# A change to a kernel

A Trainium2 kernel in raw Bass. Each change is traced through the code before it is run; then its result is given, and at the end why.

## The inputs

From the reference program:

~~~python
kernel_name = 'mk_early_fusion_embed_d4_tok_img768_r4_b00562'
~~~

The reference program's inputs, by name, type and shape:

~~~text
x: float32 [16, 3, 84, 84]
x_txt: int32 [16, 77]
L0_tok_conv_w: float32 [192, 3, 16, 16]
L0_tok_conv_b: float32 [192]
L0_tok_pos_table: float32 [1024, 192]
L0_txt_token_embeddings: float32 [50257, 192]
L0_attn_position_embeds: float32 [511, 192]
L0_attn_Wq: float32 [4, 48, 192]
L0_attn_Wk: float32 [4, 48, 192]
L0_attn_bk: float32 [768]
L0_attn_Wv: float32 [4, 48, 48]
L0_attn_bv: float32 [192]
L0_attn_r_kernel: float32 [192, 12, 64]
L0_attn_r_w_bias: float32 [12, 64]
L0_attn_r_r_bias: float32 [12, 64]
L0_attn_Wo: float32 [192, 192]
L0_attn_bo: float32 [192]
L0_attn_gamma: float32 [192]
L0_attn_beta: float32 [192]
L0_ffn_slots: float32 [64, 192]
L0_ffn_scale: float32 [64]
L0_ffn_fc1_weight: float32 [64, 192, 768]
L0_ffn_fc1_bias: float32 [64, 768]
L0_ffn_fc2_weight: float32 [64, 768, 192]
L0_ffn_fc2_bias: float32 [64, 192]
L0_ffn_norm_weight: float32 [192]
L1_attn_ln1_g: float32 [192]
L1_attn_ln1_b: float32 [192]
L1_attn_in_proj_w: float32 [192, 768]
L1_attn_conv_w: float32 [384, 4]
L1_attn_conv_b: float32 [384]
L1_attn_out_proj_w: float32 [384, 192]
L1_attn_ln2_g: float32 [192]
L1_attn_ln2_b: float32 [192]
L1_attn_qkv_w: float32 [192, 576]
L1_attn_qkv_b: float32 [576]
L1_attn_attn_proj_w: float32 [192, 192]
L1_attn_attn_proj_b: float32 [192]
L1_attn_ln3_g: float32 [192]
L1_attn_ln3_b: float32 [192]
L1_attn_ffn1_w: float32 [192, 768]
L1_attn_ffn1_b: float32 [768]
L1_attn_ffn2_w: float32 [768, 192]
L1_attn_ffn2_b: float32 [192]
L1_ffn_router_w: float32 [8, 192]
L1_ffn_w1: float32 [8, 512, 192]
L1_ffn_w2: float32 [8, 192, 512]
L2_attn_w_q: float32 [192, 768]
L2_attn_w_k: float32 [192, 768]
L2_attn_w_v: float32 [192, 768]
L2_attn_w_o: float32 [768, 192]
L2_attn_b_o: float32 [192]
L2_ffn_in_weight: float32 [768, 192]
L2_ffn_in_bias: float32 [768]
L2_ffn_out_weight: float32 [768, 192]
L3_attn_W_qkv: float32 [192, 576]
L3_attn_b_qkv: float32 [576]
L3_ffn_router_w: float32 [8, 192]
L3_ffn_w1: float32 [8, 192, 768]
L3_ffn_b1: float32 [8, 768]
L3_ffn_w2: float32 [8, 768, 192]
L3_ffn_b2: float32 [8, 192]
~~~

## The kernel

This version passes the check below. Parts that the changes do not touch are left out, as marked.

~~~python
from contextlib import ExitStack, contextmanager
import numpy as np
import concourse.bass as bass
from concourse import mybir
F32 = mybir.dt.float32
I32 = mybir.dt.int32
ACT = mybir.ActivationFunctionType
ALU = mybir.AluOpType
AX = mybir.AxisListType
NB = 16
T = 102
NPATCH = 25
D = 192
KD = 96
GB = 4
NG = NB // GB
TG = GB * T
HEADS = 12
HPU = 3
UPB = HEADS // HPU
TU = HPU * T
FF = 768
FT = FF // 128
NSLOT = 64
NE = 8
I1 = 512
INNER = 384
CT3 = INNER // 128
KCONV = 4
RING = 4
# ... lines 31 to 33 left out
EPS = 1e-5
# ... lines 35 to 37 left out
W1_LOADS = 6 + 8 + 8
W2_LOADS = 8 + 7
SBANKS, TBANKS, OBANKS, XBANKS, FBANKS = (0, 1), (2, 3), (4, 5), (6, 7), (2, 3, 6, 7)
class Count:
# ... lines 42 to 46 left out
        self.turns_of_banks = {}
    def now(self, name):
        n = self.total.get(name, 0) + self.turn.get(name, 0)
        per = self.per.get(name, 0)
        return n + self.i * per if self.i is not None and per else n
    def one(self, name, by=1):
        self.turn[name] = self.turn.get(name, 0) + by
        return by
    def take(self, name, by=1):
        self.one(name, by)
        return self.now(name)
    def bank(self, banks):
# ... lines 59 to 64 stand in the diff
        self.turn, self.per, self.turns_of_banks = {}, {}, {}
        self.i = None
    @contextmanager
    def loop(self, engine, times):
        self._settle(1)
        key = (self.who, self.loops)
        self.loops += 1
        self.per = dict(self.notes.get(key, {}))
        with engine.Fori(0, times) as i:
            self.i = i
            yield i
            self.notes[key] = dict(self.turn)
        self._settle(times)
def build(nc, t, out, scratch, flat, notes):
    ctx = ExitStack()
    with ctx:
        def sb(name, shape, dt=F32):
            return ctx.enter_context(nc.sbuf_tensor(name, shape, dt))
        sem = {}
# ... lines 84 to 86 left out
        H = sb("H", [T, NB, D])
        XN = sb("XN", [T, GB, D])
        X1 = sb("X1", [T, GB, D])
        XT = sb("XT", [KD, 2, TG])
# ... lines 91 to 97 left out
        HT = sb("HT", [128, FT, TG])
        W1 = [sb(f"W1_{r}", [KD, 2, FF]) for r in range(RING)]
        W2 = [sb(f"W2_{r}", [128, FT, D]) for r in range(RING)]
# ... lines 101 to 106 stand in the diff
        LG4, CW, DW = per_slot(PT[0]), per_slot(PB[1]), per_slot(PT[1])
# ... lines 108 to 124 left out
        LG = sb("LG", [T, NB, NE])
# ... lines 126 to 145 left out
        wq0, wk0, wv0 = a0(KD, 2, 384), a0(KD, 2, 384), a0(KD, 2, KD)
# ... lines 147 to 149 left out
        bv0, bo0, gamma0, beta0 = a0(T, D), a0(T, D), a0(T, D), a0(T, D)
        QR = a0(128, 6, TG)
        PR = a0(T, HEADS, NREL)
        POS = [a0(T, HEADS, T) for _ in range(2)]
# ... lines 154 to 159 left out
        fb1 = sb("fb1", [128, NSLOT, FT])
        fb2 = sb("fb2", [KD, 2, NSLOT])
        a1 = area()
        XALL = a1(KD, 2, NB * T)
        win1, wout1 = a1(KD, 2, 2 * INNER), a1(128, CT3, D)
        cw1, cb1 = a1(128, CT3, KCONV), a1(128, CT3)
        g1 = a1(KD, 3, 2)
        b1 = a1(KD, 3, 2)
        wqkv1, wqk1 = a1(KD, 2, 3 * D), a1(KD, 2, 2 * 384)
        bqk1, bv1 = a1(128, 6), a1(T, D)
        wp1, bp1 = a1(KD, 2, D), a1(T, D)
        wf1, bf1, wf2, bf2 = a1(KD, 2, FF), a1(128, FT), a1(128, FT, D), a1(T, D)
# ... lines 172 to 174 left out
        wq2, wk2, wv2 = a2(KD, 2, FF), a2(KD, 2, FF), a2(KD, 2, FF)
        wo2, bo2 = a2(128, 6, D), a2(T, D)
        wi2, bi2, wu2 = a2(KD, 2, FF), a2(128, FT), a2(128, FT, D)
        wqkv3, bqk3, bv3 = a2(KD, 2, 3 * D), a2(KD, 4), a2(T, D)
        decay = a2(T, T)
        rt3, bb1, bb2 = a2(KD, 2, NE), a2(128, NE, FT), a2(NE, D)
        psum = [ctx.enter_context(nc.psum_tensor(f"bank{k}", [128, 512], F32)) for k in range(8)]
# ... lines 182 to 185 left out
        signal("patches_loaded", "ids_loaded", "words_loaded", "w0_loaded", "w1_loaded", "w2_loaded",
               "slots_loaded",
               "constants_ready", "area_cleared", "w0_cleared", "padded",
# ... lines 189 to 195 stand in the diff
               "probs_in", "probs_ready",
# ... lines 197 to 214 left out
        def _(sp):
            at = Count("sp", notes)
            def load(dst, src, name):
                sp.dma_start(dst, src).then_inc(sem[name], at.one(name, 16))
# ... lines 219 to 237 left out
            for dst, name in ((SL, "slots"), (slS, "slot_scale"), (nw0, "norm_weight"), (fb1, "fc1_bias"),
                              (fb2, "fc2_bias"), (rt1, "router1")):
                load(dst if name == "slots" else dst[:], t[name], "slots_loaded")
# ... lines 241 to 252 stand in the diff
            with at.loop(sp, NG) as g:
                for bb in range(GB):
                    here = scratch[bass.ds(g * GB + bb, 1)].rearrange("o t n -> (o t) n")
                    sp.wait_ge(sem["pr_ready"], at.take("pr_ready"))
                    sp.dma_start(here, PR.rearrange("p h n -> p (h n)")
                                 ).then_inc(sem["pr_stored"], at.one("pr_stored", 16))
                    sp.wait_ge(sem["pr_stored"], at.now("pr_stored"))
                    if bb < 2:
                        sp.wait_ge(sem["pos_used"], at.now("pos_used"))
                    else:
                        sp.wait_ge(sem["pos_used"], at.take("pos_used"))
# ... lines 264 to 266 left out
# ... lines 267 to 277 stand in the diff
            with at.loop(sp, NG) as g:
                sp.wait_ge(sem["out_ready"], at.take("out_ready"))
                sp.dma_start(out[:, bass.ds(g * GB, GB), :], H[:, bass.ds(g * GB, GB), :]
                             ).then_inc(sem["out_stored"], at.one("out_stored", 16))
            sp.wait_ge(sem["out_stored"], 16 * NG)
        @block.gpsimd
        def _(pool):
            at = Count("pool", notes)
            def step(ins):
                ins.then_inc(sem["pool_step"], at.one("pool_step"))
                pool.wait_ge(sem["pool_step"], at.now("pool_step"))
# ... lines 289 to 308 left out
            def power(half, rows=T, width=GB):
                pool.wait_ge(sem["power_in"], at.take("power_in"))
# ... lines 311 to 373 stand in the diff
# ... lines 374 to 376 left out
            def step(ins):
                ins.then_inc(sem["vector_step"], at.one("vector_step"))
                dve.wait_ge(sem["vector_step"], at.now("vector_step"))
            def give(ins, name):
                ins.then_inc(sem[name], at.one(name))
            def full(k):
                dve.wait_ge(sem[f"bank_full{k}"], at.take(f"bank_full{k}"))
                return psum[k]
            def mark(name):
                n = at.bank(MARKS)
                give(dve.memset(marked[:, n:n + 1], 0.0), name)
            def free(ins, k):
                ins.then_inc(sem[f"bank_free{k}"], at.one(f"bank_free{k}"))
                dve.wait_ge(sem[f"bank_free{k}"], at.now(f"bank_free{k}"))
            def power(ins):
                give(ins, "power_in")
                dve.wait_ge(sem["power_out"], at.take("power_out"))
            def wide(ap, n):
                return ap.unsqueeze(2).to_broadcast([ap.shape[0], ap.shape[1], n])
            def layernorm(src, dst, eps=EPS, name=None):
                dve.sem_inc(sem["vector_passed"], 1)
                for bb in range(GB):
                    last = dve.bn_stats(ST[:, bb, :], src(bb))
                step(last)
                dve.sem_inc(sem["vector_passed"], 1)
                for bb in range(GB):
# ... lines 403 to 408 stand in the diff
                    give(last, name)
                    dve.wait_ge(sem[name], at.now(name))
                else:
# ... lines 412 to 417 stand in the diff
                k = at.bank(SBANKS)
                dve.wait_ge(sem["scores_ready"], at.take("scores_ready"))
# ... lines 420 to 422 left out
                if pos:
                    if unit == 0:
                        dve.wait_ge(sem[f"pos_loaded{bb % 2}"], at.take(f"pos_loaded{bb % 2}", 16))
                    ins = tt(p, scores, POS[bb % 2][:, HPU * unit:HPU * unit + HPU, :], ALU.add)
# ... lines 427 to 434 left out
                dve.wait_ge(sem["probs_in"], at.now("probs_in"))
# ... lines 436 to 442 left out
            def attention(dv, pos, finish):
                for s in range(STEPS):
                    if s < UNITS:
                        softmax_unit(s, pos)
                    if 0 <= s - 2 < UNITS:
                        norm_unit(s - 2, dv)
                    if last_of(s - 4) is not None:
                        bb = last_of(s - 4)
                        k = at.bank(OBANKS)
                        finish(bb, full(k)[0:T, 0:D], k)
# ... lines 453 to 466 left out
            def pairs(consume):
                for first in range(0, GB, 2):
                    k = at.bank(OBANKS)
                    o = full(k)
                    last = None
                    for bb in (first, first + 1):
                        last = consume(bb, o[0:T, (bb - first) * D:(bb - first + 1) * D])
                    free(last, k)
# ... lines 475 to 488 left out
            for first in range(0, NB, 2):
                k = at.bank(OBANKS)
                o = full(k)[0:NPATCH, 0:2 * D].rearrange("p (b d) -> p b d", b=2)
                for j in range(2):
# ... lines 493 to 511 stand in the diff
                dve.wait_ge(sem["yt_ready"], at.now("yt_ready"))
# ... lines 513 to 522 left out
                dve.wait_ge(sem["xn_ready"], at.now("xn_ready"))
# ... lines 524 to 534 left out
                give(dve.tensor_reduce(MX[:], LG4, AX.X, ALU.max), "slot_in")
                dve.wait_ge(sem["slot_in"], at.now("slot_in"))
                give(tt(CW, LG4, wide(MX[:], NSLOT), ALU.subtract), "probs_in")
                dve.wait_ge(sem["probs_in"], at.now("probs_in"))
                k = at.bank(SBANKS)
                dve.wait_ge(sem["scores_ready"], at.take("scores_ready"))
# ... lines 541 to 543 left out
                dve.wait_ge(sem["exp_ready"], at.take("exp_ready"))
# ... lines 545 to 547 left out
                dve.wait_ge(sem["exp_ready"], at.take("exp_ready"))
# ... lines 549 to 580 stand in the diff
                    y = HT[:, c, :].rearrange("p (b t) -> p b t", b=GB)
                    step(ts(y, src, cw1[:, c, 3:4], cb1[:, c:c + 1], ALU.mult, ALU.add))
                    for lag in (1, 2):
                        step(stt(y[:, :, lag:], src[:, :, :T - lag], cw1[:, c, 3 - lag:4 - lag],
                                 y[:, :, lag:], ALU.mult, ALU.add))
# ... lines 586 to 610 stand in the diff
                dve.wait_ge(sem["exp_ready"], at.take("exp_ready"))
# ... lines 612 to 630 left out
            def experts():
                for e in range(NE):
                    with at.loop(dve, NG) as g:
                        for bb0 in range(0, GB, 2):
                            k = at.bank(OBANKS)
                            o = full(k)
                            for j in range(2):
                                w = E1[1][:, bass.ds(g * GB + bb0 + j, 1), e]
                                hh = h_of(g)(bb0 + j)
# ... lines 640 to 646 stand in the diff
            k = at.bank(OBANKS)
# ... lines 648 to 654 left out
# ... lines 655 to 673 stand in the diff
# ... lines 674 to 677 left out
                k = at.bank(SBANKS)
# ... lines 679 to 686 stand in the diff
            mark("router_ready")
# ... lines 688 to 695 left out
        def _(act):
            at = Count("act", notes)
            activation = act.activation
            def give(ins, name):
                ins.then_inc(sem[name], at.one(name))
            def full(k):
                act.wait_ge(sem[f"bank_full{k}"], at.take(f"bank_full{k}"))
                return psum[k]
            def free(ins, k):
                give(ins, f"bank_free{k}")
            def mark(name):
                n = at.bank(MARKS)
                give(activation(amarked[:, n:n + 1], ident[0:1, 0:1], ACT.Copy), name)
# ... lines 709 to 723 left out
                act.wait_ge(sem["probs_in"], at.take("probs_in"))
# ... lines 725 to 773 left out
            with at.loop(act, NG) as g:
# ... lines 775 to 785 left out
                activation(YT[:, 0, :, bass.ds(g * GB, GB)], src[:, 0], ACT.Copy)
# ... lines 787 to 795 stand in the diff
                free(activation(Y2[b % 2], full(k)[0:NSLOT, 0:D], ACT.Copy), k)
            act.wait_ge(sem["w1_loaded"], 16 * W1_LOADS)
            act.wait_ge(sem["padded"], 1)
            with at.loop(act, NG) as g:
                turned(XT, g1[:, 0, :], b1[:, 0, :])
                for c in range(CT3):
                    k = at.bank(TBANKS)
# ... lines 803 to 814 stand in the diff
                with at.loop(act, NG) as g:
                    turned(XT)
                    mark("xt_ready")
# ... lines 818 to 822 left out
            act.wait_ge(sem["w2_loaded"], 16 * W2_LOADS)
            with at.loop(act, NG) as g:
# ... lines 825 to 829 left out
                attention(64, 0.125)
# ... lines 831 to 836 stand in the diff
                    free(activation((QT, KT)[dst // 2][0:KD, dst % 2, :], full(k)[0:KD, 0:TG], ACT.Identity,
                                    bias=bqk3[:, dst:dst + 1]), k)
# ... lines 839 to 848 left out
        def _(pe):
            at = Count("pe", notes)
            def claim(banks):
                k = at.bank(banks)
                pe.wait_ge(sem[f"bank_free{k}"], at.now(f"bank_full{k}") + 1)
                return k, psum[k]
            def filled(ins, k):
                ins.then_inc(sem[f"bank_full{k}"], at.one(f"bank_full{k}"))
                return k, at.now(f"bank_full{k}")
            def moved(*fillings):
                for k, n in fillings:
                    pe.wait_ge(sem[f"bank_free{k}"], n + 1)
# ... lines 861 to 867 stand in the diff
                    k, p = claim(XBANKS)
# ... lines 869 to 873 left out
# ... lines 874 to 879 stand in the diff
                return [(x[:, part, cols(bb)], w[:, part, n0:n1]) for part in range(w.shape[1])]
            def pairs(pieces):
                out = []
                for first in range(0, GB, 2):
                    k, p = claim(OBANKS)
                    for bb in (first, first + 1):
                        last = product(p[0:T, (bb - first) * D:(bb - first + 1) * D], pieces(bb))
                    out.append(filled(last, k))
                return out
# ... lines 889 to 918 left out
                        last.then_inc(sem["scores_ready"], at.one("scores_ready"))
                    if 0 <= s - 1 < UNITS:
                        pe.wait_ge(sem["probs_ready"], at.take("probs_ready"))
# ... lines 922 to 954 left out
            pe.wait_ge(sem["xn_ready"], at.take("xn_ready"))
            k, p = claim(XBANKS)
            for part in range(2):
# ... lines 958 to 963 stand in the diff
# ... lines 964 to 970 left out
            for p6 in range(6):
                k, p = claim(TBANKS)
                r_moved.append(filled(product(p[:, 0:NREL], [(rker[:, part, p6 * 128:(p6 + 1) * 128],
                                                              posT[:, part, :]) for part in range(2)]), k))
# ... lines 975 to 987 stand in the diff
                    for bb in (first, first + 1):
                        for part in range(2):
# ... lines 990 to 996 stand in the diff
# ... lines 997 to 1004 left out
            with at.loop(pe, NG) as g:
# ... lines 1006 to 1010 left out
                pe.wait_ge(sem["slot_in"], at.take("slot_in"))
# ... lines 1012 to 1016 left out
                last.then_inc(sem["scores_ready"], at.one("scores_ready"))
                pe.wait_ge(sem["slot_in"], at.take("slot_in"))
# ... lines 1019 to 1023 left out
                pe.wait_ge(sem["slot_in"], at.take("slot_in"))
# ... lines 1025 to 1034 left out
                                         start=True, stop=True)
# ... lines 1036 to 1069 stand in the diff
                if s < NB:
# ... lines 1071 to 1085 left out
            pe.wait_ge(sem["w1_loaded"], 16 * W1_LOADS)
            pe.wait_ge(sem["padded"], 1)
            with at.loop(pe, NG) as g:
                xt()
                for c in range(CT3):
                    k, p = claim(SBANKS)
                    filled(product(p[:, 0:TG], two(win1, c * 128, (c + 1) * 128)), k)
                    k, p = claim(TBANKS)
# ... lines 1094 to 1099 stand in the diff
                    k, p = claim(XBANKS)
                    qk.append(filled(product(p[:, 0:TG], two(wqk1, dst * 128, (dst + 1) * 128)), k))
# ... lines 1102 to 1107 stand in the diff
                with at.loop(pe, NG) as g:
                    xt()
                    k, p = claim(OBANKS)
# ... lines 1111 to 1118 stand in the diff
                    pe.wait_ge(sem[f"w1_loaded{r}"], at.take(f"w1_loaded{r}", 16))
                    pe.wait_ge(sem[f"w2_loaded{r}"], at.take(f"w2_loaded{r}", 16))
# ... lines 1121 to 1123 left out
            pe.wait_ge(sem["router_ready"], at.take("router_ready"))
# ... lines 1125 to 1128 left out
            pe.wait_ge(sem["w2_loaded"], 16 * W2_LOADS)
            with at.loop(pe, NG) as g:
                xt()
                qk = []
# ... lines 1133 to 1142 left out
                attention(64, 2, 64, wo2)
# ... lines 1144 to 1149 stand in the diff
                    k, p = claim(XBANKS)
# ... lines 1151 to 1174 left out
def laid_out(i):
# ... lines 1176 to 1187 left out
    qkv_b = a["L1_attn_qkv_b"]
# ... lines 1189 to 1194 stand in the diff
        "pos_rows": a["L0_tok_pos_table"][pos_ids], "conv_b": rows(a["L0_tok_conv_b"], NPATCH),
# ... lines 1196 to 1202 left out
        "slots": a["L0_ffn_slots"], "slot_scale": a["L0_ffn_scale"][:, None],
# ... lines 1204 to 1210 stand in the diff
        "conv1_b": per128(a["L1_attn_conv_b"]),
# ... lines 1212 to 1214 left out
# ... lines 1215 to 1227 stand in the diff
def program(nc, shapes, notes):
# ... lines 1229 to 1246 left out
~~~

## The check

Each version is built for the chip and then run in the instruction-level simulator with its race detector on. The run must end, and the outputs must be finite and agree with the reference within bounds. A version can fail by a data race, a semaphore race, a deadlock, NaN or inf, wrong values, a read of memory that it has not written, or a refusal by the build. The simulator fills memory that was never written with NaN and refuses most reads of bytes that still belong to an earlier tile.

## Change 1, to the kernel above

~~~diff
--- before.py
+++ after.py
@@ -59,6 +59,8 @@
         n = self.turns_of_banks.get(banks, 0)
         self.turns_of_banks[banks] = n + 1
         return banks[n % len(banks)]
+    def first_banks(self):
+        self.turns_of_banks = {}
     def _settle(self, times):
         for name, n in self.turn.items():
             self.total[name] = self.total.get(name, 0) + n * times
@@ -101,6 +103,7 @@
         SLOTS = sb("SLOTS", [128, 2 * 2 * NSLOT * NB + NB * T])
         YT = SLOTS[0:KD, 0:2048].rearrange("p (k s b) -> p k s b", k=2, s=NSLOT)
         Y2T = SLOTS[0:KD, 2048:4096].rearrange("p (k s b) -> p k s b", k=2, s=NSLOT)
+        XA = SLOTS[0:T, 0:NB * D].rearrange("p (b d) -> p b d", b=NB)
         CT = SLOTS[0:NSLOT, 4096:4096 + NB * T].rearrange("p (b t) -> p b t", b=NB)
         per_slot = lambda buf: buf[:].rearrange("p h t -> p (h t)")[:, 0:GB * NSLOT].rearrange(
             "p (b s) -> p b s", b=GB)
@@ -189,7 +192,7 @@
                "vector_step", "pool_step",
                "vector_passed", "tensor_passed",
                "power_in", "power_out",
-               "xn_ready",
+               "xn_ready", "xn_taken",
                "xt_ready",
                "xt_copied",
                "scores_ready",
@@ -241,12 +244,11 @@
             def fill(r, w1, w2, rounds=1):
                 sp.wait_ge(sem[f"w1_used{r}"], at.now(f"w1_used{r}"))
                 at.one(f"w1_used{r}", rounds)
-                sp.dma_start(W1[r][:, :, 0:w1.shape[1]], w1.rearrange("(k p) f -> p k f", p=KD)
+                sp.dma_start(W1[r][:, :, 0:w1.shape[2]], w1
                              ).then_inc(sem[f"w1_loaded{r}"], 16)
                 sp.wait_ge(sem[f"w2_used{r}"], at.now(f"w2_used{r}"))
                 at.one(f"w2_used{r}")
-                k2 = w2.shape[0] // 128
-                sp.dma_start(W2[r][:, 0:k2, :], w2.rearrange("(k p) o -> p k o", p=128)
+                sp.dma_start(W2[r][:, 0:w2.shape[1], :], w2
                              ).then_inc(sem[f"w2_loaded{r}"], 16)
             for r in range(RING):
                 fill(r, t["fc1"][r], t["fc2"][r])
@@ -267,11 +269,29 @@
                     sp.dma_start(POS[bb % 2], shifted).then_inc(sem[f"pos_loaded{bb % 2}"], 16)
                 for _ in range(2):
                     at.one("pos_used")
+            def load_area(pieces, name):
+                for dst, src, p in pieces:
+                    load(dst, t[src].rearrange("(k p) n -> p k n", p=p) if p else t[src], name)
+            sp.wait_ge(sem["attn0_done"], 1)
+            sp.wait_ge(sem["area_cleared"], 1)
+            load_area(((win1, "in_proj", KD), (wout1, "out_proj", 128), (wqkv1, "qkv1", KD), (wp1, "proj1", KD),
+                       (wf1, "ffn1", KD), (wf2, "ffn2", 128), (cw1, "conv1_w", 0), (cb1, "conv1_b", 0),
+                       (g1, "ln_g", 0), (b1, "ln_b", 0), (bv1, "v1_b", 0), (bp1, "proj1_b", 0),
+                       (bf1, "ffn1_b", 0), (bf2, "ffn2_b", 0)), "w1_loaded")
+            for q in range(2):
+                for u in range(UPB):
+                    load(bqk1[32 * u:32 * u + 16, 3 * q:3 * q + 3], t["qk1_b"][q, u], "w1_loaded")
             with at.loop(sp, NSLOT // RING - 1) as j:
                 for r in range(RING):
                     s = bass.ds(j * RING + RING + r, 1)
-                    fill(r, t["fc1"][s].rearrange("o i f -> (o i) f"), t["fc2"][s].rearrange("o i f -> (o i) f"))
+                    fill(r, t["fc1"][s].rearrange("o p k f -> (o p) k f"), t["fc2"][s].rearrange("o p k f -> (o p) k f"))
             for e in range(NE):
+                if e == RING:
+                    sp.wait_ge(sem["attn1_done"], 1)
+                    load_area(((wq2, "q2", KD), (wk2, "k2", KD), (wv2, "v2", KD), (wo2, "o2", 128),
+                               (wi2, "in2", KD), (wu2, "up2", 128), (wqkv3, "qkv3", KD), (rt3, "router3", KD),
+                               (bo2, "o2_b", 0), (bi2, "in2_b", 0), (bqk3, "qk3_b", 0), (bv3, "v3_b", 0),
+                               (decay, "decay", 0), (bb1, "m3b1", 0), (bb2, "m3b2", 0)), "w2_loaded")
                 fill(e % RING, t["m1w1"][e], t["m1w2"][e], NG)
             for e in range(NE):
                 fill(e % RING, t["m3w1"][e], t["m3w2"][e], NG)
@@ -311,63 +331,53 @@
                 pool.tensor_tensor(RS[0:rows, 0:width], VE[0:rows, 0:width], expo[0:rows, half, 0:width],
                                    ALU.pow).then_inc(sem["power_out"], at.one("power_out"))
             power(1, NSLOT, 1)
+            def powers(n):
+                for _ in range(n):
+                    power(0)
+            powers(1)
+            with at.loop(pool, NG - 1):
+                powers(2)
+            powers(1)
+            pool.wait_ge(sem["attn0_done"], 1)
+            pool.memset(bqk1, 0.0).then_inc(sem["area_cleared"], 1)
             with at.loop(pool, NG):
-                power(0)
-                power(0)
-            pool.wait_ge(sem["attn0_done"], 1)
+                powers(2)
+                power(1)
             step(pool.memset(wqk1, 0.0))
-            step(pool.memset(bqk1, 0.0))
-            def load(dst, src, name):
-                pool.dma_start(dst, src).then_inc(sem[name], at.one(name, 16))
-            for dst, name, p in ((win1, "in_proj", KD), (wout1, "out_proj", 128), (wqkv1, "qkv1", KD),
-                                 (wp1, "proj1", KD), (wf1, "ffn1", KD), (wf2, "ffn2", 128)):
-                load(dst, t[name].rearrange("(k p) n -> p k n", p=p), "w1_loaded")
-            for dst, name in ((cw1, "conv1_w"), (cb1, "conv1_b"), (g1, "ln_g"), (b1, "ln_b"), (bv1, "v1_b"),
-                              (bp1, "proj1_b"), (bf1, "ffn1_b"), (bf2, "ffn2_b")):
-                load(dst, t[name], "w1_loaded")
-            for q in range(2):
-                for u in range(UPB):
-                    load(bqk1[32 * u:32 * u + 16, 3 * q:3 * q + 3], t["qk1_b"][q, u], "w1_loaded")
-            pool.wait_ge(sem["w1_loaded"], at.now("w1_loaded"))
+            pool.wait_ge(sem["w1_loaded"], 16 * W1_LOADS)
             for k in range(2):
                 for q in range(2):
                     dst = wqk1[:, k, q * 384:(q + 1) * 384].rearrange("p (j u d) -> p u j d", j=HPU, d=32)
                     src = wqkv1[:, k, q * D:(q + 1) * D].rearrange("p (u j d) -> p u j d", j=HPU, d=16)
                     last = pool.tensor_copy(dst[:, :, :, 0:16], src)
             last.then_inc(sem["padded"], 1)
-            with at.loop(pool, NG):
-                power(0)
-                power(0)
-                power(1)
-            with at.loop(pool, NG):
-                power(0)
-                power(0)
+            def gate():
                 for c in range(CT3):
                     pool.wait_ge(sem["gate_ready"], at.take("gate_ready"))
                     pool.tensor_tensor(QT[:, c, :], HT[:, c, :], HT[:, 3 + c, :], ALU.mult
                                        ).then_inc(sem["gated"], at.one("gated"))
-                power(0)
-                power(0)
+            powers(2)
+            with at.loop(pool, NG - 1):
+                powers(2)
+                gate()
+            powers(1)
+            gate()
+            with at.loop(pool, 2 * NG - 1):
+                powers(1)
             def router_copies():
-                with at.loop(pool, NG) as g:
-                    power(0)
+                def copy(g):
                     pool.wait_ge(sem["xt_ready"], at.take("xt_ready"))
                     pool.tensor_copy(XALL[:, :, bass.ds(g * TG, TG)], XT[:]
                                      ).then_inc(sem["xt_copied"], at.one("xt_copied"))
-            pool.wait_ge(sem["attn1_done"], 1)
-            for dst, name, p in ((wq2, "q2", KD), (wk2, "k2", KD), (wv2, "v2", KD), (wo2, "o2", 128),
-                                 (wi2, "in2", KD), (wu2, "up2", 128), (wqkv3, "qkv3", KD), (rt3, "router3", KD)):
-                load(dst, t[name].rearrange("(k p) n -> p k n", p=p), "w2_loaded")
-            for dst, name in ((bo2, "o2_b"), (bi2, "in2_b"), (bqk3, "qk3_b"), (bv3, "v3_b"), (decay, "decay"),
-                              (bb1, "m3b1"), (bb2, "m3b2")):
-                load(dst, t[name], "w2_loaded")
+                powers(1)
+                with at.loop(pool, NG - 1) as g:
+                    powers(1)
+                    copy(g)
+                copy(NG - 1)
+            router_copies()
             pool.memset(V[:], 1.0).then_inc(sem["constants_ready"], 1)
-            router_copies()
-            with at.loop(pool, NG):
-                power(0)
-            with at.loop(pool, NG):
-                power(0)
-                power(0)
+            with at.loop(pool, 3 * NG):
+                powers(1)
             router_copies()
         @block.vector
         def _(dve):
@@ -403,6 +413,8 @@
                     last = dve.bn_aggr(MV[:, bb, :], ST[:, bb, :])
                 step(last)
                 power(ts(VE[:], MV[:, :, 1], eps, None, ALU.add))
+                if name:
+                    dve.wait_ge(sem["xn_taken"], at.now(name))
                 for bb in range(GB):
                     last = ts(dst(bb), src(bb), MV[:, bb, 0:1], RS[:, bb:bb + 1], ALU.subtract, ALU.mult)
                 if name:
@@ -412,6 +424,19 @@
                     step(last)
             xn = lambda bb: XN[:, bb, :]
             x1 = lambda bb: X1[:, bb, :]
+            def group(buf, g):
+                return buf[:, bass.ds(g * GB, GB), :]
+            def spread(v):
+                return v.unsqueeze(1).to_broadcast([T, GB, D])
+            def in_turns(prepare, consume, then):
+                with at.loop(dve, NG - 1) as g:
+                    prepare(g + 1)
+                    consume(g)
+                then()
+                consume(NG - 1)
+                at.first_banks()
+            def a_of(g):
+                return lambda bb: XA[:, bass.ds(g * GB + bb, 1), :].rearrange("p o d -> p (o d)")
             def h_of(g):
                 return lambda bb: H[:, bass.ds(g * GB + bb, 1), :].rearrange("p o d -> p (o d)")
             def softmax_unit(n, pos):
@@ -493,19 +518,18 @@
                     last = tt(H[0:NPATCH, first + j, :], o[:, j, :], posE[:, 0, :], ALU.add)
                 free(last, k)
             dve.wait_ge(sem["w0_loaded"], W0_LOADS)
-            with at.loop(dve, NG) as g:
-                h = h_of(g)
-                layernorm(h, xn, name="xn_ready")
+            def prepare_a0(g):
+                layernorm(h_of(g), xn, name="xn_ready")
+                step(tt(group(XA, g), XN[:], spread(bo0), ALU.add))
+            def attend_0(g):
                 values(V, 16, bv0)
-                def finish(bb, o, k):
-                    free(tt(X1[:, bb, :], o, XN[:, bb, :], ALU.add), k)
-                    step(tt(X1[:, bb, :], X1[:, bb, :], bo0, ALU.add))
-                attention(16, True, finish)
-                layernorm(x1, x1, eps=1e-9)
-                for bb in range(GB):
-                    step(tt(X1[:, bb, :], X1[:, bb, :], gamma0, ALU.mult))
-                    step(tt(X1[:, bb, :], X1[:, bb, :], beta0, ALU.add))
-                    step(tt(h(bb), h(bb), x1(bb), ALU.add))
+                attention(16, True, lambda bb, o, k: free(tt(a_of(g)(bb), o, a_of(g)(bb), ALU.add), k))
+                layernorm(a_of(g), a_of(g), eps=1e-9)
+                step(tt(group(XA, g), group(XA, g), spread(gamma0), ALU.mult))
+                step(tt(group(XA, g), group(XA, g), spread(beta0), ALU.add))
+                step(tt(group(H, g), group(H, g), group(XA, g), ALU.add))
+            prepare_a0(0)
+            in_turns(prepare_a0, attend_0, lambda: None)
             mark("attn0_done")
             with at.loop(dve, NG) as g:
                 layernorm(h_of(g), x1)
@@ -549,32 +573,37 @@
                 step(dve.tensor_reduce(SM[0:NSLOT, :], DP, AX.X, ALU.add))
                 step(dve.reciprocal(RC[0:NSLOT, :], SM[0:NSLOT, :]))
                 give(tt(DP, DP, wide(RC[0:NSLOT, :], T), ALU.mult), "slot_in")
-            with at.loop(dve, NSLOT // RING) as j:
-                for half in range(2):
-                    k = at.bank(SBANKS)
-                    dve.wait_ge(sem["scores_ready"], at.take("scores_ready"))
-                    o = psum[k][:, 0:2 * FT * NB].rearrange("p (a b) -> p a b", b=NB)
-                    bias = fb1[:, bass.ds(j * RING + 2 * half, 2), :].rearrange("p s k -> p (s k)")
-                    dst = HT[:, half, 0:2 * FT * NB].rearrange("p (a b) -> p a b", b=NB)
-                    give(tt(dst, o, wide(bias, NB), ALU.add), "probs_in")
-                for half in range(2):
-                    k = at.bank(OBANKS)
-                    o = full(k)[0:KD, 0:4 * NB].rearrange("p (s m b) -> p s m b", s=2, m=2)
-                    for m in range(2):
-                        where = bass.ds(j * RING + 2 * half, 2)
-                        last = tt(Y2T[:, m, where, :], o[:, :, m, :], wide(fb2[:, m, where], NB), ALU.add)
-                    free(last, k)
-                    mark(f"w2_used{2 * half}")
-                    mark(f"w2_used{2 * half + 1}")
+            def slot_hidden(r):
+                dve.wait_ge(sem["scores_ready"], at.take("scores_ready"))
+                o = psum[SBANKS[r % 2]][:, 0:FT * NB].rearrange("p (a b) -> p a b", b=NB)
+                return o, HT[:, r % 2, 0:FT * NB].rearrange("p (a b) -> p a b", b=NB)
+            def slot_bias(s, r):
+                o, dst = slot_hidden(r)
+                give(tt(dst, o, wide(fb1[:, s, :].rearrange("p o k -> p (o k)"), NB), ALU.add), "probs_in")
+            def slot_output(s, r):
+                k = OBANKS[r % 2]
+                o = full(k)[0:KD, 0:2 * NB].rearrange("p (m b) -> p m b", m=2)
+                bias = wide(fb2[:, :, s].rearrange("p m o -> p (m o)"), NB)
+                free(tt(Y2T[:, :, s, :].rearrange("p m o b -> p (m o) b"), o, bias, ALU.add), k)
+                mark(f"w2_used{r}")
+            slot_bias(bass.ds(0, 1), 0)
+            with at.loop(dve, NSLOT // RING - 1) as j:
+                for r in range(RING):
+                    slot_bias(bass.ds(j * RING + r + 1, 1), (r + 1) % RING)
+                    slot_output(bass.ds(j * RING + r, 1), r)
+            for r in range(RING):
+                if r < RING - 1:
+                    slot_bias(bass.ds(NSLOT - RING + r + 1, 1), r + 1)
+                slot_output(bass.ds(NSLOT - RING + r, 1), r)
             for first in range(0, NB, 2):
                 k = at.bank(OBANKS)
                 o = full(k)[0:T, 0:2 * D].rearrange("p (b d) -> p b d", b=2)
                 free(tt(H[:, first:first + 2, :], H[:, first:first + 2, :], o, ALU.add), k)
             dve.wait_ge(sem["padded"], 1)
-            with at.loop(dve, NG) as g:
-                h = h_of(g)
-                layernorm(h, x1)
-                layernorm(x1, xn, name="xn_ready")
+            def prepare_c1(g):
+                layernorm(h_of(g), a_of(g))
+                layernorm(a_of(g), xn, name="xn_ready")
+            def convolve(g):
                 for c in range(CT3):
                     k = at.bank(SBANKS)
                     src = full(k)[:, 0:TG].rearrange("p (b t) -> p b t", b=GB)
@@ -586,25 +615,30 @@
                     give(stt(y[:, :, 3:], src[:, :, :T - 3], cw1[:, c, 0:1], y[:, :, 3:],
                              ALU.mult, ALU.add), "conv_ready")
                     mark(f"bank_free{k}")
-                pairs(lambda bb, o: tt(X1[:, bb, :], X1[:, bb, :], o, ALU.add))
-                layernorm(x1, xn, name="xn_ready")
+                pairs(lambda bb, o: tt(a_of(g)(bb), a_of(g)(bb), o, ALU.add))
+            def prepare_a1(g):
+                layernorm(a_of(g), xn, name="xn_ready")
+                step(tt(group(XA, g), group(XA, g), spread(bp1), ALU.add))
+            def attend_1(g):
                 values(V, 16, bv1)
-                def finish(bb, o, k):
-                    free(tt(X1[:, bb, :], X1[:, bb, :], o, ALU.add), k)
-                    step(tt(X1[:, bb, :], X1[:, bb, :], bp1, ALU.add))
-                attention(16, False, finish)
-                layernorm(x1, xn, name="xn_ready")
-                pairs(lambda bb, o: tt(X1[:, bb, :], X1[:, bb, :], o, ALU.add))
-                for bb in range(GB):
-                    step(tt(X1[:, bb, :], X1[:, bb, :], bf2, ALU.add))
-                    step(tt(h(bb), h(bb), x1(bb), ALU.add))
+                attention(16, False, lambda bb, o, k: free(tt(a_of(g)(bb), a_of(g)(bb), o, ALU.add), k))
+            def prepare_f1(g):
+                layernorm(a_of(g), xn, name="xn_ready")
+                step(tt(group(XA, g), group(XA, g), spread(bf2), ALU.add))
+            def mlp_1(g):
+                pairs(lambda bb, o: tt(a_of(g)(bb), a_of(g)(bb), o, ALU.add))
+                step(tt(group(H, g), group(H, g), group(XA, g), ALU.add))
+            def prepare_h(g):
+                layernorm(h_of(g), xn, name="xn_ready")
+            prepare_c1(0)
+            in_turns(prepare_c1, convolve, lambda: prepare_a1(0))
+            in_turns(prepare_a1, attend_1, lambda: prepare_f1(0))
+            in_turns(prepare_f1, mlp_1, lambda: prepare_h(0))
             mark("attn1_done")
-            def router_inputs():
-                with at.loop(dve, NG) as g:
-                    layernorm(h_of(g), xn, name="xn_ready")
-                    k = at.bank(OBANKS)
-                    o = full(k)[0:T, 0:GB * NE].rearrange("p (b e) -> p b e", b=GB)
-                    free(dve.tensor_copy(LG[:, bass.ds(g * GB, GB), :], o), k)
+            def logits(g):
+                k = at.bank(OBANKS)
+                o = full(k)[0:T, 0:GB * NE].rearrange("p (b e) -> p b e", b=GB)
+                free(dve.tensor_copy(LG[:, bass.ds(g * GB, GB), :], o), k)
             def probabilities():
                 step(dve.tensor_reduce(E2[0][:], LG[:], AX.X, ALU.max))
                 give(tt(E1[0], LG[:], wide(E2[0][:], NE), ALU.subtract), "probs_in")
@@ -640,7 +674,7 @@
                                 last = stt(hh, o[0:T, j * D:(j + 1) * D], w, hh, ALU.mult, ALU.add)
                             free(last, k)
                     mark(f"w2_used{e % RING}")
-            router_inputs()
+            in_turns(prepare_h, logits, lambda: None)
             probabilities()
             mark("router_ready")
             best_two()
@@ -655,19 +689,15 @@
             experts()
             dve.wait_ge(sem["w2_loaded"], 16 * W2_LOADS)
             dve.wait_ge(sem["constants_ready"], 2)
-            with at.loop(dve, NG) as g:
-                h = h_of(g)
-                layernorm(h, xn, name="xn_ready")
+            def prepare_a2(g):
+                layernorm(h_of(g), xn, name="xn_ready")
+                step(tt(group(H, g), group(H, g), spread(bo2), ALU.add))
+            def attend_2(g):
                 values(V, 64, None)
-                def finish(bb, o, k):
-                    free(tt(h(bb), h(bb), o, ALU.add), k)
-                    step(tt(h(bb), h(bb), bo2, ALU.add))
-                attention(64, False, finish)
-            with at.loop(dve, NG) as g:
-                h = h_of(g)
-                layernorm(h, xn, name="xn_ready")
-                pairs(lambda bb, o: tt(h(bb), h(bb), o, ALU.add))
-                layernorm(h, xn, name="xn_ready")
+                attention(64, False, lambda bb, o, k: free(tt(h_of(g)(bb), h_of(g)(bb), o, ALU.add), k))
+            def mlp_2(g):
+                pairs(lambda bb, o: tt(h_of(g)(bb), h_of(g)(bb), o, ALU.add))
+            def attend_3(g):
                 for first in range(0, GB, 2):
                     k = at.bank(OBANKS)
                     o = full(k)
@@ -679,8 +709,12 @@
                 o = full(k)[0:T, 0:TG].rearrange("p (b t) -> p b t", b=GB)
                 free(stt(PT[0][:], o, float(np.float32(1) / np.sqrt(np.float32(D))),
                          decay.unsqueeze(1).to_broadcast([T, GB, T]), ALU.mult, ALU.mult), k)
-                pairs(lambda bb, o: tt(h(bb), h(bb), o, ALU.add))
-            router_inputs()
+                mlp_2(g)
+            prepare_a2(0)
+            in_turns(prepare_a2, attend_2, lambda: prepare_h(0))
+            in_turns(prepare_h, mlp_2, lambda: prepare_h(0))
+            in_turns(prepare_h, attend_3, lambda: prepare_h(0))
+            in_turns(prepare_h, logits, lambda: None)
             probabilities()
             best_two()
             share()
@@ -787,9 +821,9 @@
                 free(activation(YT[:, 1, :, bass.ds(g * GB, GB)], src[:, 1], ACT.Copy), k)
                 mark("yt_ready")
             with at.loop(act, NSLOT // RING) as j:
-                for half in range(2):
+                for r in range(RING):
                     act.wait_ge(sem["probs_in"], at.take("probs_in"))
-                    h = HT[:, half, 0:2 * FT * NB]
+                    h = HT[:, r % 2, 0:FT * NB]
                     give(activation(h, h, ACT.Gelu), "probs_ready")
             for b in range(NB):
                 k = at.bank(XBANKS)
@@ -803,12 +837,14 @@
                     free(activation(HT[:, 3 + c, :], full(k)[:, 0:TG], ACT.Silu), k)
                     act.wait_ge(sem["conv_ready"], at.take("conv_ready"))
                     give(activation(HT[:, c, :], HT[:, c, :], ACT.Silu), "gate_ready")
+            with at.loop(act, NG) as g:
                 turned(XT, g1[:, 1, :], b1[:, 1, :])
                 for dst in range(6):
                     k = at.bank(XBANKS)
                     free(activation((QT, KT)[dst // 3][:, dst % 3, :], full(k)[:, 0:TG], ACT.Identity,
                                     bias=bqk1[:, dst:dst + 1]), k)
                 attention(16, 0.25)
+            with at.loop(act, NG) as g:
                 turned(XT, g1[:, 2, :], b1[:, 2, :])
                 hidden(FT, ACT.Gelu, lambda m: bf1[:, m:m + 1])
             def router_inputs():
@@ -831,6 +867,7 @@
             with at.loop(act, NG) as g:
                 turned(XT)
                 hidden(FT, ACT.Gelu, lambda m: bi2[:, m:m + 1])
+            with at.loop(act, NG) as g:
                 turned(XT)
                 for dst in range(4):
                     k = at.bank(XBANKS)
@@ -861,7 +898,14 @@
             def product(dst, pieces):
                 for n, (lhsT, rhs) in enumerate(pieces):
                     last = pe.matmul(dst, lhsT, rhs, start=n == 0, stop=n == len(pieces) - 1)
+                    if n == 0 and len(pieces) > 1:
+                        say_taken(last)
                 return last
+            fresh = []
+            def say_taken(ins):
+                if fresh:
+                    fresh.clear()
+                    ins.then_inc(sem["xn_taken"], 1)
             def turn_group(src):
                 out = []
                 for part in range(2):
@@ -874,6 +918,7 @@
             def xt():
                 pe.wait_ge(sem["xn_ready"], at.take("xn_ready"))
                 moved(*turn_group(XN))
+                fresh.append(True)
             def two(w, n0, n1, x=XT):
                 return [(w[:, part, n0:n1], x[:, part, :]) for part in range(2)]
             def token_rows(x, bb, w, n0=0, n1=D):
@@ -958,6 +1003,7 @@
                 last = pe.transpose(p[0:KD, part * NSLOT:(part + 1) * NSLOT], SL2[:, part * KD:(part + 1) * KD],
                                     ident[0:NSLOT, 0:NSLOT])
             filled(last, k)
+            fresh.append(True)
             pe.wait_ge(sem["patches_loaded"], 64)
             for first in range(0, NB, 2):
                 k, p = claim(OBANKS)
@@ -975,13 +1021,6 @@
             moved(*r_moved[-2:])
             with at.loop(pe, NG) as g:
                 xt()
-                qk = []
-                for w in (wq0, wk0):
-                    for p6 in range(6):
-                        k, p = claim(XBANKS)
-                        part, c = p6 // 3, (p6 % 3) * 128
-                        qk.append(filled(pe.matmul(p[:, 0:TG], w[:, part, c:c + 128], XT[:, part, :],
-                                                   start=True, stop=True), k))
                 v_moved = []
                 for first in range(0, GB, 2):
                     k, p = claim(OBANKS)
@@ -990,7 +1029,15 @@
                             c = (bb - first) * D + part * KD
                             last = pe.matmul(p[0:T, c:c + KD], XT[:, part, cols(bb)], wv0[:, part, :],
                                              start=True, stop=True)
+                            say_taken(last)
                     v_moved.append(filled(last, k))
+                qk = []
+                for w in (wq0, wk0):
+                    for p6 in range(6):
+                        k, p = claim(XBANKS)
+                        part, c = p6 // 3, (p6 % 3) * 128
+                        qk.append(filled(pe.matmul(p[:, 0:TG], w[:, part, c:c + 128], XT[:, part, :],
+                                                   start=True, stop=True), k))
                 moved(*qk[-2:], *v_moved)
                 def pos(bb):
                     for pair in POS_PAIRS:
@@ -1036,34 +1083,37 @@
                 y_moved = filled(last, k)
             last_bank = y_moved[0]
             pe.wait_ge(sem[f"bank_free{last_bank}"], at.now(f"bank_full{last_bank}") + 1)
-            with at.loop(pe, NSLOT // RING) as j:
-                for half in range(2):
-                    k = at.bank(SBANKS)
-                    for n in range(2):
-                        r = 2 * half + n
-                        pe.wait_ge(sem[f"w1_loaded{r}"], at.take(f"w1_loaded{r}", 16))
-                        for m in range(FT):
-                            c = (n * FT + m) * NB
-                            last = product(psum[k][:, c:c + NB],
-                                           [(W1[r][:, part, m * 128:(m + 1) * 128],
-                                             YT[:, part, bass.ds(j * RING + r, 1), :].rearrange("p o b -> p (o b)"))
-                                            for part in range(2)])
-                    last.then_inc(sem["scores_ready"], at.one("scores_ready"))
-                for half in range(2):
-                    k, p = claim(OBANKS)
-                    pe.wait_ge(sem["probs_ready"], at.take("probs_ready"))
-                    for n in range(2):
-                        r = 2 * half + n
-                        pe.wait_ge(sem[f"w2_loaded{r}"], at.take(f"w2_loaded{r}", 16))
-                        for m in range(2):
-                            for f in range(FT):
-                                c = (n * FT + f) * NB
-                                last = pe.matmul(p[0:KD, (n * 2 + m) * NB:(n * 2 + m + 1) * NB],
-                                                 W2[r][:, f, m * KD:(m + 1) * KD], HT[:, half, c:c + NB],
-                                                 start=f == 0, stop=f == FT - 1)
-                                if m == 0 and f == 0:
-                                    last.then_inc(sem[f"w1_used{r}"], at.one(f"w1_used{r}"))
-                    o_moved = filled(last, k)
+            def slot_in(s, r):
+                k = SBANKS[r % 2]
+                pe.wait_ge(sem[f"w1_loaded{r}"], at.take(f"w1_loaded{r}", 16))
+                for m in range(FT):
+                    last = product(psum[k][:, m * NB:(m + 1) * NB],
+                                   [(W1[r][:, part, m * 128:(m + 1) * 128],
+                                     YT[:, part, s, :].rearrange("p o b -> p (o b)")) for part in range(2)])
+                last.then_inc(sem["scores_ready"], at.one("scores_ready"))
+            def slot_out(r, done_with=None):
+                k = OBANKS[r % 2]
+                pe.wait_ge(sem[f"bank_free{k}"], at.now(f"bank_full{k}") + 1)
+                pe.wait_ge(sem["probs_ready"], at.take("probs_ready"))
+                pe.wait_ge(sem[f"w2_loaded{r}"], at.take(f"w2_loaded{r}", 16))
+                for m in range(2):
+                    for f in range(FT):
+                        last = pe.matmul(psum[k][0:KD, m * NB:(m + 1) * NB], W2[r][:, f, m * KD:(m + 1) * KD],
+                                         HT[:, r % 2, f * NB:(f + 1) * NB], start=f == 0, stop=f == FT - 1)
+                        if m == 0 and f == 0 and done_with is not None:
+                            last.then_inc(sem[f"w1_used{done_with}"], at.one(f"w1_used{done_with}"))
+                return filled(last, k)
+            slot_in(bass.ds(0, 1), 0)
+            pe.wait_ge(sem["scores_ready"], at.now("scores_ready"))
+            pe.sem_inc(sem["w1_used0"], at.one("w1_used0"))
+            with at.loop(pe, NSLOT // RING - 1) as j:
+                for r in range(RING):
+                    slot_in(bass.ds(j * RING + r + 1, 1), (r + 1) % RING)
+                    slot_out(r, (r + 1) % RING)
+            for r in range(RING):
+                if r < RING - 1:
+                    slot_in(bass.ds(NSLOT - RING + r + 1, 1), r + 1)
+                o_moved = slot_out(r, r + 1 if r < RING - 1 else None)
             pe.wait_ge(sem[f"bank_free{o_moved[0]}"], at.now(f"bank_full{o_moved[0]}") + 1)
             y2 = {}
             for s in range(NB + 1):
@@ -1094,6 +1144,7 @@
                     filled(product(p[:, 0:TG], two(win1, INNER + c * 128, INNER + (c + 1) * 128)), k)
                 pe.wait_ge(sem["gated"], at.take("gated", CT3))
                 pairs(lambda bb: token_rows(QT[:, 0:CT3, :], bb, wout1))
+            with at.loop(pe, NG) as g:
                 xt()
                 qk = []
                 for dst in range(6):
@@ -1102,6 +1153,7 @@
                 v_moved = pairs(lambda bb: token_rows(XT, bb, wqkv1, 2 * D, 3 * D))
                 moved(*qk[-2:], *v_moved)
                 attention(16, 4, 16, wp1)
+            with at.loop(pe, NG) as g:
                 xt()
                 mlp(FT, wf1, lambda part: XT[:, part, :], wf2)
             def router_inputs(w):
@@ -1111,8 +1163,7 @@
                     for bb in range(GB):
                         last = product(p[0:T, bb * NE:(bb + 1) * NE], token_rows(XT, bb, w, 0, NE))
                     filled(last, k)
-                    at.take("xt_copied")
-                pe.wait_ge(sem["xt_copied"], at.now("xt_copied"))
+                    pe.wait_ge(sem["xt_copied"], at.take("xt_copied"))
             def experts(tiles):
                 for e in range(NE):
                     r = e % RING
@@ -1144,6 +1195,7 @@
             with at.loop(pe, NG) as g:
                 xt()
                 mlp(FT, wi2, lambda part: XT[:, part, :], wu2)
+            with at.loop(pe, NG) as g:
                 xt()
                 qk = []
                 for dst in range(4):
@@ -1189,6 +1241,7 @@
     far = np.arange(T)[None, :] - np.arange(T)[:, None]
     decay = np.where(far >= 0, np.float32(0.99) ** far.astype(np.float32), np.float32(0)).astype(np.float32)
     tiled = lambda v: v.reshape(-1, 2, 2, HPU, 64).transpose(0, 1, 3, 2, 4).reshape(v.shape)
+    in_rows = lambda v, p: v.reshape(v.shape[0], -1, p, v.shape[2]).transpose(0, 2, 1, 3)
     t = {
         "patchT": patches,
         "convT": a["L0_tok_conv_w"].reshape(D, KP).T.reshape(KP // 128, 128, D).transpose(1, 0, 2),
@@ -1204,7 +1257,7 @@
         "norm_weight": rows(a["L0_ffn_norm_weight"]),
         "fc1_bias": a["L0_ffn_fc1_bias"].reshape(NSLOT, FT, 128).transpose(2, 0, 1),
         "fc2_bias": a["L0_ffn_fc2_bias"].reshape(NSLOT, 2, KD).transpose(2, 1, 0),
-        "fc1": a["L0_ffn_fc1_weight"], "fc2": a["L0_ffn_fc2_weight"],
+        "fc1": in_rows(a["L0_ffn_fc1_weight"], KD), "fc2": in_rows(a["L0_ffn_fc2_weight"], 128),
         "in_proj": a["L1_attn_in_proj_w"], "out_proj": a["L1_attn_out_proj_w"], "qkv1": a["L1_attn_qkv_w"],
         "proj1": a["L1_attn_attn_proj_w"], "ffn1": a["L1_attn_ffn1_w"], "ffn2": a["L1_attn_ffn2_w"],
         "conv1_w": a["L1_attn_conv_w"].reshape(CT3, 128, KCONV).transpose(1, 0, 2),
@@ -1215,13 +1268,13 @@
         "v1_b": rows(qkv_b[2 * D:]), "proj1_b": rows(a["L1_attn_attn_proj_b"]),
         "ffn1_b": per128(a["L1_attn_ffn1_b"]), "ffn2_b": rows(a["L1_attn_ffn2_b"]),
         "router1": a["L1_ffn_router_w"].T.reshape(2, KD, NE).transpose(1, 0, 2),
-        "m1w1": a["L1_ffn_w1"].transpose(0, 2, 1), "m1w2": a["L1_ffn_w2"].transpose(0, 2, 1),
+        "m1w1": in_rows(a["L1_ffn_w1"].transpose(0, 2, 1), KD), "m1w2": in_rows(a["L1_ffn_w2"].transpose(0, 2, 1), 128),
         "q2": tiled(a["L2_attn_w_q"]), "k2": tiled(a["L2_attn_w_k"]), "v2": a["L2_attn_w_v"], "o2": a["L2_attn_w_o"],
         "o2_b": rows(a["L2_attn_b_o"]), "in2": a["L2_ffn_in_weight"].T, "in2_b": per128(a["L2_ffn_in_bias"]),
         "up2": a["L2_ffn_out_weight"],
         "qkv3": a["L3_attn_W_qkv"], "qk3_b": a["L3_attn_b_qkv"][:2 * D].reshape(4, KD).T,
         "v3_b": rows(a["L3_attn_b_qkv"][2 * D:]), "decay": decay,
-        "router3": a["L3_ffn_router_w"].T, "m3w1": a["L3_ffn_w1"], "m3w2": a["L3_ffn_w2"],
+        "router3": a["L3_ffn_router_w"].T, "m3w1": in_rows(a["L3_ffn_w1"], KD), "m3w2": in_rows(a["L3_ffn_w2"], 128),
         "m3b1": a["L3_ffn_b1"].reshape(NE, FT, 128).transpose(2, 0, 1), "m3b2": a["L3_ffn_b2"],
     }
     return {k: np.ascontiguousarray(v) for k, v in t.items()}
~~~

### Trace

1. The hunks in order.
- `first_banks` empties `turns_of_banks`.
- `XA` is `SLOTS[0:T, 0:3072]`, which overlaps `YT` (0:2048) and `Y2T` (2048:4096) on partitions 0 to 95, and not `CT` (from 4096).
- `xn_taken` is a new semaphore.
- `fill` takes inputs pre-arranged as [p, k, f].
- sp takes over both area loads, and pool loses them. `area_cleared` was already named in `signal`.
- pool's power counts are re-dealt around peeled loops.
- dve: `layernorm` with a name waits `xn_taken`. New `in_turns`, with each stage prepared one group ahead.
- Slot experts go one slot at a time, with skewed loops.
- act and pe loops are split per stage. pe gains `say_taken`, `fresh`, `slot_in` and `slot_out`.
- `laid_out` uses `in_rows`.

2. Layout. `in_rows` of [64,192,768] with p=96 reshapes to (64,2,96,768) and transposes to (64,96,2,768). `fc1[r]` is [96,2,768] and `w1.shape[2]` is 768, matching `W1[r][:, :, 0:768]`. For fc2, [64,768,192] becomes (64,128,6,192), so `w2.shape[1]` = 6 and the destination is `W2[r][:, 0:6, :]`. `m1w1` transposes first and then splits. All agree in (k p) order.

3. `xn_taken` counts. Does `wait_ge(xn_taken, at.now(name))` match? dve's first use is the slot normalisation giving `xn_ready` (give at line 513 or earlier; `dve.wait_ge(sem["xn_ready"], at.now("xn_ready"))` follows). pe takes it once and turns `SL2`; `fresh.append(True)` follows the fill, so one `xn_taken` is owed for it. The next `product` with more than one piece pays it (patches or rker). Counting the slot normalisation's, n gives of `xn_ready` precede the wait for n takens. Layernorm 1 needs `xn_taken` >= 1, layernorm 2 needs >= 2. pe pays one after each `xt()`.

4. Does the Python-level `fresh` survive loops? In a pe loop the body is traced once: `xt()` appends, then the first multi-piece `product` clears. In stage 0 the explicit `say_taken(last)` pays on the first `wv0` matmul. Each loop iteration therefore increments once. Line 964-970 and the patch products are partly left out, but `r_moved.append(filled(product(... for part in range(2)])` has two pieces and stands before the loop, so the token is paid before it. What does the increment prove? The matmul follows the transposes of both halves on pe, so they have read XN. `moved` makes pe wait for act's frees first.

5. Slots stage: the FFN0 loop `layernorm(h_of(g), x1)` feeds `xn_ready`, whose give is at omitted line 513-522. pe lines 997-1010 are partly left out. If dve gives `xn_ready` there directly, `at.now("xn_ready")` counts it, and pe must pay one taken. Does it call `xt()`? The printed line is `dve.wait_ge(sem["xn_ready"], at.now("xn_ready"))`, so a give does stand there. In the pe slot loop either `xt()` or a take plus `turn_group` precedes line 1010. If it is not `xt()`, pe owes NG = 4 takens and the named layernorm in `prepare_c1(0)` waits forever. The call inside that loop is left out, so this cannot be decided from it.

6. Powers. Stage A0: one in `prepare_a0(0)`. The loop of 3 has prepare(1) + attend(1) = 2 each, and the last consume has 1. pool: 1, 3×2, 1. They match. `attn0_done` follows. Pool then waits `attn0_done`, does the memset and loops NG × (2 + `power(1)`) for the slot stage, as before. Stage C1: `prepare_c1(0)` has 2 powers. Three trips have 2 plus a gate. `prepare_a1(0)` has 1, then a gate. pool: 2, 3×(2+gate), 1, gate. They match.

7. A1 and F1. A1: loop 3×1, then `prepare_f1(0)` 1, making 4. F1: 3, then `prepare_h(0)` 1, making 4. The total is 8. pool has 2·NG−1 = 7 and then `powers(1)` at the head of `router_copies`, making 8. Router: three prepares with copy, then the last copy. They match. Later: `prepare_a2(0)` 1 + A2 loop 3 + 1 + MLP loop 3 + 1 + A3 loop 3 + 1 = 13. pool: 3·NG = 12 plus 1. They match.

8. `fresh` in attention 1: `xt()` then `product(... two(wqk1 ...))` pays. MLP: `mlp` is left out, but its products of w1 have two pieces. Router: `token_rows` over `XT` has 2 pieces and pays.

9. Can a one-ahead prepare deadlock? Trip g: dve's `prepare(g+1)` waits `xn_taken` = g+1, paid by pe's first product for group g. That product needs a claimed bank: in convolve, SBANKS bank 0. Its free is held by dve only for earlier work, already consumed in program order. It also needs act's XT copy, and act's earlier group is finished with its queue. In attend_0 the first product needs an OBANKS bank, freed by dve before. With qk before v, the first product would need an XBANKS bank, which is freed by act anyway. No cycle appears.

10. XN writes against dve's own reads. `prepare_a0` step: `XA = XN + bo0` runs under `step`, and the next layernorm writes XN after it. The give is also waited for. Named writes reach XN while pe reads XN for transposes: closed by `xn_taken`. `a_of` in `prepare_c1` uses `layernorm(h, a_of(g))`, overlapping YT/Y2T. The last readers of Y2T are pe's transposes, which act copies into Y2. XA in stage 0 precedes YT's writers: act writes YT in the slot loop after `xn_ready`. dve's last XA read is under `step`. CT sits apart.

11. H as residual in A2: `H += bo2` after layernorm, fine. In A2 the old order added bo2 afterwards, the same sum. In `attend_3`, `prepare_h(g+1)` reads only group g+1. Between stages, `prepare_h(0)` runs before `consume(3)`, and group 0 is done by then. pe's loops split in the same order. In F1 `then` is `prepare_h(0)` before `mlp_1(3)`, and H group 0 was updated in trip 0. Math holds: XA = A + bf2, then MLP, then H += XA.

12. Bank rotation. `in_turns` traces two copies; a peeled consume comes after the loop. `_settle` at loop end clears turns, so the last consume starts at bank 0 as in a loop trip. `first_banks` resets before the next stage when it begins without a loop. pe's loop trip also starts from the first bank each trip. In C1 `then` (a1 prepare) takes no banks. mark's `MARKS` rotation also resets: are two marks on one `marked` column adjacent across the reset? `mark` writes the same cells already at each loop boundary.

13. `at.now` inside a peeled loop. `per` comes from `notes` under (who, loops), so `now` = total + i·per + turn. For `xn_ready` in trip i: total 1 + i. The wait is right. `full(k)` uses take, the same.

14. Slots. dve `slot_bias(0)`; pe `slot_in(0)` posts `scores_ready`. pe then waits `scores_ready` at `at.now`, and dve also waits on that. Trip j,r: `slot_in(r+1)` writes SBANKS[(r+1)%2]. Was the bank read? dve's read of slot s−1 in that bank gave `probs_in`; act gave `probs_ready`, taken by pe in `slot_out(s−1)` before `slot_in(s+1)`. HT[r%2] for s+1 is written by dve after `scores_ready` s+1; pe's `slot_out(s-1)` read HT[r%2], its matmuls preceding `slot_in(s+1)` in PE order. The in-order completion is stated by the Trainium skill's TensorE page.

15. `w1_used`: in `slot_out(s, done_with=r+1)` the increment on its first matmul follows `slot_in(s+1)`. Counts: `w1_used0` gets 1 + 15 (from r=3 in trips) = 16; `w1_used1..3` get 15 + 1 = 16. sp expects 16 rounds. The first `w1_used0` increment: `pe.sem_inc` after waiting `scores_ready` ≥ now, which follows completion. `w2_used{r}` is marked after `free` per slot. OBANKS[r%2] in `slot_out` waits at.now(bank_full)+1, which is right.

16. Does `slot_out` act on a correct entry bank state? `scores_ready` banks SBANKS have no free protocol, and the earlier user read them before `slot_in` via y_moved. Act's `h = HT[:, r % 2, 0:FT*NB]` matches dve. Single-element dims `p o d` rearranges: `YT[:, part, s, :]` with a ds keeps `o`. `Y2T[:, :, s, :].rearrange("p m o b -> p (m o) b")` merges m stride 1024 with o of size 1; `fb2[:, :, s]` likewise becomes p (m o). Merging with a size-1 dim is a reshape that can be expressed.

17. sp order. `w1` area loads wait `attn0_done` and `area_cleared`, where pool's memset of bqk1 also waits `attn0_done`. wqk1's memset is by pool after the slots loop, before its copy, under `step`. Do area 1 loads reach buffers still live? Area 0 is dead after `attn0_done`, but does pe or act still read it? dve consumed all outputs. The XALL part of area 1 is written only later by pool. W1_LOADS = 6+8+8 = 22; loads: 6+8 plus 8 bqk pieces. W2: 8+7 = 15. Right.

18. Deadlock on sp: at e == RING in experts, sp waits `attn1_done`. The slot fills come before and m1 fills 0 to 3 need only slot uses. The loads write area 2 (wq2...) while router 1 runs and pool's XALL uses area 1. Does area 2 overlap XALL? The old code loaded w2 at the same point, after `attn1_done`, before `router_copies`, so the a2 start (line 172-174, left out) already had to avoid XALL. Act's g1 and b1 reads ended by then. `constants_ready` from `memset(V)` now follows `router_copies`; dve waits ≥2 before `prepare_a2(0)`, and V's stage-1 readers are over.

19. `router_inputs` on pe now waits `xt_copied` each trip; pool's copy of g follows its powers for g+1. dve's `prepare_h(g+1)` power precedes `logits(g)` and gets its `power_out`. Then `layernorm` waits `xn_taken`, paid by pe's product, which needs XT from act only. pool then copies, pe goes on. The last `copy(NG-1)` has no power due. But act's next write of XT must wait for the copy: pe's wait stands before the next `xt()`, closing it.

20. X1 against marks in `layernorm(a_of(g), a_of(g), eps=1e-9)` with no name: no wait, in place, same element order as before. Register-indexed `XA` slices with `spread` views stay fp32 in SBUF with equal start partition 0. Reading `posE`, `bf2` in area 1 before load: dve waits `padded`, after pool waits 16·22.

21. Weighing. Power, slot and bank counts all close. The riskiest access is the early XN write by dve, closed by `dve.wait_ge(sem["xn_taken"], at.now(name))` against `ins.then_inc(sem["xn_taken"], 1)`. The residual doubt is the omitted slot-stage pe lines of step 5. A pass is forecast.

Verdict before the run: it passes the check (chance of passing: 73 in 100).

### Result

The version passed the check.

## Why change 1 passed

A near version failed with a data race:

~~~text
RaceCondition: Single-core race (core 0)
WRITE(XT) without proper synchronization with prior op READ(XT) which is Pool instruction #98, but this WRITE is only synchronized with Pool instructions through #97.
Prior Instruction I-552 :  PL TensorCopy out=[dt.float32@AREA_set:R[Pool_tmp_557][[13620, 96], [1632, 2], [1, 408]]] in=[dt.float32@XT_set:[[816, 96], [1, 816]]]  update:S[xt_copied]++1
Current Instruction I-6331 : ACT Activation wait:S[bank_full6]>=R[Activation_tmp_6328] out=[dt.float32@XT_set:[[816, 96], [1, 408]]] in=[dt.float32@bank6_set:[[512, 96], [1, 408]], 0, 1, 0] func=ActivationFunctionType.Copy  update:S[bank_free6]++1
~~~

From that version to this one:

~~~diff
--- before.py
+++ after.py
@@ -60,4 +60,6 @@
         self.turns_of_banks[banks] = n + 1
         return banks[n % len(banks)]
+    def first_banks(self):
+        self.turns_of_banks = {}
     def _settle(self, times):
         for name, n in self.turn.items():
@@ -433,4 +435,5 @@
                 then()
                 consume(NG - 1)
+                at.first_banks()
             def a_of(g):
                 return lambda bb: XA[:, bass.ds(g * GB + bb, 1), :].rearrange("p o d -> p (o d)")
@@ -1161,6 +1164,5 @@
                         last = product(p[0:T, bb * NE:(bb + 1) * NE], token_rows(XT, bb, w, 0, NE))
                     filled(last, k)
-                    at.take("xt_copied")
-                pe.wait_ge(sem["xt_copied"], at.now("xt_copied"))
+                    pe.wait_ge(sem["xt_copied"], at.take("xt_copied"))
             def experts(tiles):
                 for e in range(NE):
~~~

The near version broke in the router stage, where Pool copies `XT` and ACT refills it. In the kernel before the change, each Pool trip ran `power(0)` and then the copy. DVE could therefore not produce group g+1 before Pool had passed copy g, and the chain `power_out`, `xn_ready`, `bank_full` also held back ACT's next `XT` write. The change runs `powers(1)` for group g+1 before `copy(g)`, so that chain no longer covers the copy.

The line that restores the order is `pe.wait_ge(sem["xt_copied"], at.take("xt_copied"))` in every trip. PE issues the next `xt()` transposes only after the copy has incremented `xt_copied`, and ACT writes `XT` only after those transposes fill a bank.

The near version kept `at.take("xt_copied")` in the loop and waited once, after the loop. It also lacked `first_banks`, which only resets the rotation by which banks are chosen and adds no wait on Pool's copy. The message fits exactly. ACT's write (I-6331) waits on `bank_full6` and is ordered with Pool only through #97. Pool's copy (I-552), which reads `XT`, is #98. The rule comes from the message: a write must be synchronized with the earlier read of the same bytes. The ordering chain comes from the code. Neither run settles anything about the chip.

The trace in hindsight. The forecast was right. Step 19 decided it: copy g follows the power for g+1, and PE's wait precedes the next `xt()`. Step 21 named a different riskiest access, the early `XN` write.

False steps:
- Step 9, "`prepare(g+1)` waits `xn_taken` = g+1". With the slot normalisation counted, stage A0 waits for g+2.
- Step 13, "For `xn_ready` in trip i: total 1 + i". It is 2 + i there: slots one, `prepare_a0(0)` one.
- Step 20 has `posE` guarded by `padded`. DVE reads it in the patch loop, before that wait.

Step 3 attached the slot-loop `xn_ready` wait to the slot normalisation.

Step 5 rested on left-out PE lines. The pass settles that the tokens balance. Step 18's `a2` start is also left out; no race was reported there.

To carry over. When software pipelining moves one engine's next-group work ahead of its read of a shared buffer, check which ordering the old program order gave for free, and find a wait in every trip that holds back the buffer's next writer.
